# A change to a kernel

A Trainium2 kernel in Tile for eight cores. Each change is traced through the code before it is run; then its result is given, and at the end why.

## The inputs

From the reference program:

~~~python
kernel_name = 'mk_prb_d1_jaxref_r8_989fe9'
_drawn_inputs = setup_float32
def setup_float32(seed: int=0):
    np.random.seed(seed)
    _w = jnp.asarray
    def _L0_attn_setup():
        import jax, jax.numpy as jnp
        import numpy as np
        H = 16
        TOPK_RATIO = 0.05
        LN_EPS = 1e-05
        def _layernorm(t, gamma, beta):
            mu = t.mean(-1, keepdims=True)
            var = t.var(-1, keepdims=True)
            return (t - mu) * jax.lax.rsqrt(var + LN_EPS) * gamma + beta
        key = jax.random.key(0)
        ks = jax.random.split(key, 4)
        B, N, C = (2, 256, 128)
        x = jax.random.normal(ks[0], (B, N, C), dtype=jnp.float32)
        Wqkv = jax.random.normal(ks[1], (3 * C, C), dtype=jnp.float32) * (1.0 / np.sqrt(C))
        Wproj = jax.random.normal(ks[2], (C, C), dtype=jnp.float32) * (1.0 / np.sqrt(C))
        return {'x': x, 'Wqkv': Wqkv, 'bqkv': jnp.zeros((3 * C,), jnp.float32), 'q_gamma': jnp.ones((C // H,), jnp.float32), 'q_beta': jnp.zeros((C // H,), jnp.float32), 'k_gamma': jnp.ones((C // H,), jnp.float32), 'k_beta': jnp.zeros((C // H,), jnp.float32), 'alpha': jnp.full((H,), 0.5, jnp.float32), 'Wproj': Wproj, 'bproj': jnp.zeros((C,), jnp.float32)}
    _L0_attn_in = _L0_attn_setup()
    def _L0_ffn_setup():
        import jax, jax.numpy as jnp
        import numpy as np
        NUM_OPS, B, T, D = (8, 8, 64, 128)
        key = jax.random.key(0)
        k1, k2, k3, k4 = jax.random.split(key, 4)
        x = jax.random.normal(k1, (B, T, D), dtype=jnp.float32)
        W = jax.random.normal(k2, (NUM_OPS, D, D), dtype=jnp.float32) * 0.02
        b = jnp.zeros((NUM_OPS, D), dtype=jnp.float32)
        logits = 0.001 * jax.random.normal(k3, (NUM_OPS,), dtype=jnp.float32)
        u = jax.random.uniform(k4, (NUM_OPS,), dtype=jnp.float32, minval=1e-06, maxval=1.0 - 1e-06)
        return {'x': x, 'W': W, 'b': b, 'logits': logits, 'u': u}
    _L0_ffn_in = _L0_ffn_setup()
    _d = {'L0_attn_x': _L0_attn_in['x'], 'L0_attn_Wqkv': _L0_attn_in['Wqkv'], 'L0_attn_bqkv': _L0_attn_in['bqkv'], 'L0_attn_q_gamma': _L0_attn_in['q_gamma'], 'L0_attn_q_beta': _L0_attn_in['q_beta'], 'L0_attn_k_gamma': _L0_attn_in['k_gamma'], 'L0_attn_k_beta': _L0_attn_in['k_beta'], 'L0_attn_alpha': _L0_attn_in['alpha'], 'L0_attn_Wproj': _L0_attn_in['Wproj'], 'L0_attn_bproj': _L0_attn_in['bproj'], 'L0_ffn_W': _L0_ffn_in['W'], 'L0_ffn_b': _L0_ffn_in['b'], 'L0_ffn_logits': _L0_ffn_in['logits'], 'L0_ffn_u': _L0_ffn_in['u']}
    _x0 = _d['L0_attn_x']
    _d['L0_attn_x'] = jax.random.normal(jax.random.fold_in(jax.random.key(0), 1), (32, 256, 128), dtype=_x0.dtype)
    del _x0
    return _d
def setup_float32(seed=0):
    import zlib
    import numpy as np
    out = dict(_drawn_inputs(seed))
    spreads = {'L0_attn_bqkv': (0.0, 0.1),
     'L0_attn_q_gamma': (1.0, 0.2),
     'L0_attn_q_beta': (0.0, 0.1),
     'L0_attn_k_gamma': (1.0, 0.2),
     'L0_attn_k_beta': (0.0, 0.8),
     'L0_attn_alpha': (0.5, 0.6),
     'L0_attn_bproj': (0.0, 0.1),
     'L0_ffn_b': (0.0, 0.1)}
    factors = {}
    for name, (base, spread) in spreads.items():
        noise = np.random.default_rng([zlib.crc32(name.encode()), seed]).standard_normal(out[name].shape)
        drawn = base * np.exp(spread * noise) if base else spread * noise
        out[name] = jnp.asarray(drawn.astype(out[name].dtype))
    for name, factor in factors.items():
        out[name] = (out[name] * factor).astype(out[name].dtype)
    return out
def setup_inputs():
    return {k: jnp.asarray(v).astype(jnp.bfloat16) for k, v in setup_float32(0).items()}
~~~

## The kernel

This version passes the check below. Parts that the changes do not touch are left out, as marked.

~~~python
import numpy as np
import ml_dtypes
import concourse.bass as bass
from concourse import mybir
F32, F16, BF16, F32R, U16 = mybir.dt.float32, mybir.dt.float16, mybir.dt.bfloat16, mybir.dt.float32r, mybir.dt.uint16
ALU = mybir.AluOpType
AF = mybir.ActivationFunctionType
AX = mybir.AxisListType
NB = 4
SCALE = 1.0 / float(np.sqrt(8.0))
EPS = 1e-5
def input_shard_spec():
    return {"L0_attn_x": (("core_a", "core_b", "hbm"), None, None)}
def kernel(tc, ins, outs):
    nc = tc.nc
    V, A, G, T, S = nc.vector, nc.scalar, nc.gpsimd, nc.tensor, nc.sync
    x, out = ins["L0_attn_x"], outs[0]
    blk = (np.arange(128)[:, None] // 8 == np.arange(128)[None, :] // 8).astype(np.float32)
    eye = np.eye(128, dtype=np.float32)
    sel = np.zeros((128, 4, 128), np.float32)
    for g in range(4):
        for j in range(4):
# ... lines 23 to 33 left out
    with (
# ... lines 35 to 38 left out
        tc.tile_pool(name="dram", bufs=1, space=bass.MemoryType.DRAM) as dp,
    ):
        xts = [cp.tile([128, 2, 128], BF16, name=f"xt{b}") for b in range(NB)]
        S.dma_start(out=xts[0][:], in_=x[0].rearrange("(p t) c -> p t c", t=2))
        wq = cp.tile([128, 3, 128], BF16, name="wq")
        A.dma_start(out=wq[:], in_=ins["L0_attn_Wqkv"].rearrange("(s o) c -> o s c", s=3))
        k16 = cp.tile([128, 3, 128], F16, name="k16")
# ... lines 46 to 48 left out
        rw = cp.tile([1, 640], BF16, name="rw")
# ... lines 50 to 55 left out
        def row(nm, lo=0, n=None):
            a, m = off[nm]
            return rw[0:1, a + lo:a + lo + (m if n is None else n)]
        def load_row(eng, nm):
            eng.dma_start(out=row(nm), in_=ins[nm][:].unsqueeze(0))
        load_row(S, "L0_attn_bqkv")
        bavg = cp.tile([128, 128], F32R, name="bavg")
        for nm in ("L0_attn_k_gamma", "L0_attn_k_beta", "L0_attn_q_gamma", "L0_attn_q_beta"):
            load_row(S, nm)
        ksel = cp.tile([128, 2, 4, 128], F16, name="ksel")
# ... lines 66 to 68 left out
        wp_ = cp.tile([128, 128], BF16, name="wp_")
        S.dma_start(out=wp_[:], in_=ins["L0_attn_Wproj"][:, :])
        kexp = cp.tile([64, 512], F16, name="kexp")
# ... lines 72 to 75 left out
        fb = cp.tile([2, 128], BF16, name="fb")
        S.dma_start(out=fb[0:1], in_=ins["L0_attn_bproj"][:].unsqueeze(0))
        epst = cp.tile([128, 1], F32, name="epst")
        V.memset(epst[:], EPS)
        onec = cp.tile([128, 1], F32, name="onec")
        V.memset(onec[:], 1.0)
        e8 = cp.tile([128, 1], BF16, name="e8")
        V.memset(e8[:], 1e-8)
        ones = cp.tile([1, 256], BF16, name="ones")
        V.memset(ones[:], 1.0)
        ones2 = cp.tile([2, 128], BF16, name="ones2")
        V.memset(ones2[:], 1.0)
        KP = cp.tile([128, 4, 256], F16, name="KP")
        QP = [cp.tile([128, 4, 256], F16, name=f"QP{b}") for b in range(2)]
        QTM = [cp.tile([128, 2, 4, 4, 32], F16, name=f"QTM{b}") for b in range(2)]
        VP = [cp.tile([128, 2, 16, 9], BF16, name=f"VP{b}") for b in range(NB)]
        KE = [[cp.tile([128, 4, 256], F16, name=f"KE{b}{g}") for g in range(4)] for b in range(2)]
        KT = [[cp.tile([128, 4, 256], F16, name=f"KT{b}{g}") for g in range(4)] for b in range(2)]
        KD = [[cp.tile([128, 4, 128], F16, name=f"KD{b}{g}") for g in range(4)] for b in range(2)]
        KN = cp.tile([128, 4, 128], F16, name="KN")
        B8 = [cp.tile([128, 2, 4, 9], F32, name=f"B8{b}") for b in range(3)]
        for t_ in B8:
            V.memset(t_[:], 3.0e38)
        idr = cp.tile([128, 2, 128], F32R, name="idr")
        def zero(t_):
            G.memset(t_[:].rearrange("p j n -> p (j n)").bitcast(F32), 0.0)
        def zero_set(b):
            G.memset(QTM[b][:], 0.0)
            for k in (1, 2, 3) if b else (0,):
                G.memset(VP[k][:], 1.0)
            if b:
                zero(QP[b])
            for ts_ in (KD, KE, KT):
                for t_ in ts_[b]:
                    zero(t_)
                yield
        def set_rows(b, keys):
            for g in range(4):
                t_, (lo, n, i) = keys[b][g], (13, 1, 5) if keys is KE else (8, 5, 0)
                S.dma_start(out=t_[32 * g + lo:32 * g + lo + n], in_=ck16[i:i + n, :].rearrange("r (j n) -> r j n", j=4))
        for _ in zero_set(0):
# ... lines 117 to 119 left out
        wqk = cp.tile([128, 256], F16, name="wqk")
        bqk = cp.tile([128, 2], BF16, name="bqk")
        bqc = cp.tile([128, 2], F32, name="bqc")
        bqr = cp.tile([1, 256], F16, name="bqr")
        wv = cp.tile([128, 128], BF16, name="wv")
        gb = cp.tile([128, 4], F32, name="gb")
        pw = pp.tile([128, 512], F32, name="pw", tag="st", bufs=4)
        pc = pp.tile([128, 16], F32, name="pc", tag="st", bufs=4)
        rx = cp.tile([1, 4, 16, 8], BF16, name="rx")
        def first_consts():
            T.matmul(pw[:, 0:128], lhsT=wq[:, 0, :], rhs=cmat, start=True, stop=True)
            T.matmul(pw[:, 128:256], lhsT=wq[:, 1, :], rhs=cmat, start=True, stop=True)
            T.matmul(pw[:, 256:384], lhsT=wq[:, 2, :], rhs=ident, start=True, stop=True)
            for i in range(2):
                T.matmul(pc[:, i:i + 1], lhsT=row("L0_attn_bqkv", 128 * i, 128), rhs=ones[0:1, 0:1], start=True, stop=True)
            A.copy(out=wqk[:], in_=pw[:, 0:256])
            A.copy(out=bqk[:], in_=pc[:, 0:2])
        def more_consts():
            T.matmul(pc[:, 8:10], lhsT=cmat, rhs=bqk[:], start=True, stop=True)
            A.copy(out=bqc[:], in_=pc[:, 8:10])
            A.activation(bavg[:], bmask, AF.Copy, scale=0.125)
            V.tensor_copy(rx[:], row("L0_attn_q_gamma", 0, 32).rearrange("p (i d) -> p i d", i=4).unsqueeze(2).to_broadcast([1, 4, 16, 8]))
        def gain_consts():
            for i in range(4):
                T.matmul(pc[:, 2 + i:3 + i], lhsT=rx[0:1, i].rearrange("p a d -> p (a d)"), rhs=ones[0:1, 0:1], start=True, stop=True)
            V.tensor_copy(gb[:], pc[:, 2:6])
        def more_consts2():
            for i, c in enumerate((1.0, -1.0)):
                A.activation(idr[:, i, :], ident, AF.Copy, scale=c)
            A.copy(out=wv[:], in_=pw[:, 256:384])
            pb = pp.tile([1, 256], F32, name="pb", tag="sc", bufs=3)
            for i in range(2):
                T.matmul(pb[:, 128 * i:128 * i + 128], lhsT=bqk[:, i:i + 1], rhs=cmat, start=True, stop=True)
            A.copy(out=bqr[:], in_=pb[:])
        late = {}
        def late_consts():
            pw2 = pp.tile([128, 512], F32, name="ms", tag="st", bufs=4)
            T.matmul(pw2[:, 0:128], lhsT=wp_[:], rhs=ident, start=True, stop=True)
            wpt = cp.tile([128, 128], F32, name="wpt")
            A.copy(out=wpt[:], in_=pw2[:, 0:128])
            al = cp.tile([128, 6], F32, name="al")
            ax = cp.tile([1, 16, 8], BF16, name="ax")
            G.tensor_copy(ax[:], row("L0_attn_alpha").unsqueeze(2).to_broadcast([1, 16, 8]))
            yield 3
            pa = pp.tile([128, 32], F32, name="pa", tag="st", bufs=4)
            T.matmul(pa[:, 0:1], lhsT=ax[:].rearrange("p a d -> p (a d)"), rhs=ones[0:1, 0:1], start=True, stop=True)
            T.matmul(pa[:, 8:16], lhsT=ones[:, 0:128], rhs=row("L0_ffn_logits"), start=True, stop=True)
            T.matmul(pa[:, 16:24], lhsT=ones[:, 0:128], rhs=row("L0_ffn_u"), start=True, stop=True)
            lu = cp.tile([128, 2, 8], F32, name="lu")
            A.copy(out=lu[:].rearrange("p a b -> p (a b)"), in_=pa[:, 8:24])
            alb = cp.tile([128, 1], F32, name="alb")
            A.copy(out=alb[:], in_=pa[:, 0:1])
            yield 2
            A.activation(al[:, 0:1], alb[:], AF.Abs)
            A.activation(al[:, 2:3], alb[:], AF.Sign)
            A.activation(al[:, 1:2], al[:, 0:1], AF.Exp, scale=-1.0)
            lnu = cp.tile([128, 8], F32, name="lnu")
            A.activation(lnu[:], lu[:, 1, :], AF.Ln)
            yield 2
            lm = cp.tile([128, 8], F32, name="lm")
            V.max(out=lm[:], in_=lu[:, 0, :])
            yield 2
            A.activation(al[:, 3:4], al[:, 1:2], AF.Ln, bias=onec[:])
            A.activation(al[:, 3:4], al[:, 3:4], AF.Exp, scale=-1.0)
            el = cp.tile([128, 8], F32, name="el")
            A.activation(el[:], lu[:, 0, :], AF.Exp, bias=lm[:, 0:1], scale=-1.0)
            yield 2
            G.tensor_scalar(al[:, 3:4], al[:, 3:4], -0.5, al[:, 2:3], op0=ALU.add, op1=ALU.mult)
            G.tensor_scalar(al[:, 4:5], al[:, 3:4], 1.0, 0.5, op0=ALU.mult, op1=ALU.add)
            G.tensor_scalar(al[:, 5:6], al[:, 3:4], -1.0, 0.5, op0=ALU.mult, op1=ALU.add)
            for i, nm in ((4, "wpa"), (5, "wpn")):
                late[nm] = cp.tile([128, 128], BF16, name=nm)
                G.tensor_scalar(late[nm][:], wpt[:], al[:, i:i + 1], 1.0, op0=ALU.mult, op1=ALU.mult)
            sc = cp.tile([128, 8], F32, name="sc")
            G.tensor_tensor(sc[:], el[:], lnu[:], op=ALU.mult)
            yield 6
            sm = cp.tile([128, 8], F32, name="sm")
            V.max(out=sm[:], in_=sc[:])
            si = cp.tile([128, 8], mybir.dt.uint32, name="si")
            V.max_index(out=si[:], in_max=sm[:], in_values=sc[:])
            yield
            idx = S.value_load(si[0:1, 0:1], min_val=0, max_val=7)
            wf = cp.tile([128, 128], BF16, name="wf")
            S.dma_start(out=wf[:], in_=ins["L0_ffn_W"][bass.ds(idx, 1)].rearrange("o d e -> d (o e)"))
            S.dma_start(out=fb[1:2], in_=ins["L0_ffn_b"][bass.ds(idx, 1), :])
            late.update(wf=wf)
        st = {}
        every = [cp.tile([128, 8, 256], BF16, name=f"every{b}") for b in range(NB)]
        def fill_keys(b, dst):
            for g in range(4):
                st[b]["fill"](dst[b % 2][g], g, 0, 256, 512)
        def moments(b):
            mv = st.setdefault(b, {})["mv"] = cp.tile([128, 2, 2], F32, name=f"mv{b}")
            bs = bp.tile([128, 2, 6], F32, name="bs")
            for t in range(2):
                V.bn_stats(out=bs[:, t, :], in_=xts[b][:, t, :])
            for t in range(2):
                V.bn_aggr(out=mv[:, t, :], in_=bs[:, t, :])
        def prologue(b):
# ... lines 219 to 221 left out
            W = 1 if E0 else 2
# ... lines 223 to 228 left out
            rs = bp.tile([128, 2], F32, name="rs")
# ... lines 230 to 232 left out
            xn = bp.tile([128, 2, 128], F16, name="xn")
            for t in range(2):
                (V if E0 else G).tensor_scalar(xn[:, t, :], xt[:, t, :], mv[:, t, 0:1], rs[:, t:t + 1], op0=ALU.subtract, op1=ALU.mult)
            yield W if b < 2 else 3
            pt = pp.tile([128, 2, 128], F16, name="pt", tag="st", bufs=4)
            xnT = s["xnT"] = bp.tile([128, 256], F16, name="xnT", bufs=4)
            for t in range(2):
                T.transpose(pt[:, t, :], xn[:, t, :], ident)
            A.copy(out=xnT[:], in_=pt[:])
            yield W
            q3 = bp.tile([128, 640], F16, name="q3")
            qk = q3[:, 0:512].rearrange("p (i n) -> p i n", i=2)
            def affine(eng, i):
                eng.tensor_scalar(qk[:, i, :], qn[:, i, :], gb[:, i:i + 1], gb[:, 2 + i:3 + i], op0=ALU.mult, op1=ALU.add)
            if E0:
                pqs, sqs, pvs, rqs, qns = {}, {}, {}, {}, {}
                for i in (1, 0):
                    pqs[i] = pp.tile([128, 256], F32, name="pq", tag="st", bufs=4)
                    T.matmul(pqs[i][:], lhsT=wqk[:, 128 * i:128 * i + 128], rhs=xnT[:], start=True, stop=True)
                for i in (1, 0):
                    sqs[i] = bp.tile([128, 256], F32R, name=f"sq{i}", bufs=1)
                    A.activation(sqs[i][:], pqs[i][:], AF.Square, bias=bqc[:, i:i + 1])
                yield W
                for i in (1, 0):
                    pvs[i] = pp.tile([128, 256], F32, name="pv", tag="sc", bufs=3)
                    T.matmul(pvs[i][:], lhsT=bavg[:], rhs=sqs[i][:], start=True, stop=True)
                for i in (1, 0):
                    rqs[i] = bp.tile([128, 256], F32, name=f"rq{i}", bufs=1)
                    A.activation(rqs[i][:], pvs[i][:], AF.Ln, bias=epst[:])
                    A.activation(rqs[i][:], rqs[i][:], AF.Exp, scale=-0.5)
                yield W
                for i in (1, 0):
                    qns[i] = bp.tile([128, 256], F32, name=f"qn{i}", bufs=1)
                    V.scalar_tensor_tensor(qns[i][:], pqs[i][:], bqc[:, i:i + 1], rqs[i][:], op0=ALU.add, op1=ALU.mult)
                    V.tensor_scalar(qk[:, i, :], qns[i][:], gb[:, i:i + 1], gb[:, 2 + i:3 + i], op0=ALU.mult, op1=ALU.add)
                yield W
            else:
                pq = pp.tile([128, 2, 256], F32, name="pq", tag="st", bufs=4)
                sq = bp.tile([128, 2, 256], F32R, name="sq", bufs=1)
                rq = bp.tile([128, 2, 256], F32, name="rq", bufs=1)
                qn = bp.tile([128, 2, 256], F32, name="qn", bufs=1)
                qc = bp.tile([128, 2, 256], F32, name="qc", bufs=1)
                for i in (1, 0):
                    T.matmul(pq[:, i, :], lhsT=wqk[:, 128 * i:128 * i + 128], rhs=xnT[:], start=True, stop=False)
                    T.matmul(pq[:, i, :], lhsT=bqr[:, 128 * i:128 * i + 128], rhs=ones[:], start=False, stop=True)
                A.activation(sq[:], pq[:], AF.Square)
                A.copy(out=qc[:], in_=pq[:])
                yield W
                pv = pp.tile([128, 2, 256], F32, name="pv", tag="st", bufs=4)
                for i in (1, 0):
                    T.matmul(pv[:, i, :], lhsT=bavg[:], rhs=sq[:, i, :], start=True, stop=True)
                A.activation(rq[:], pv[:], AF.Ln, bias=epst[:])
                A.activation(rq[:], rq[:], AF.Exp, scale=-0.5)
                yield W
# ... lines 287 to 291 left out
                    yield 1
                yield W - 1
            def pad_out(i, j0, n, eng=A):
                pz = pp.tile([128, 2, 256], F32, name="pz", tag="st", bufs=4)
                for k in range(n):
                    T.matmul(pz[:, k, :], lhsT=ksel[:, 1 - i, j0 + k, :], rhs=qk[:, i, :], start=True, stop=True)
                dst = (KP if i else QP[0])[:, j0:j0 + n, :]
                if i:
                    A.copy(out=dst, in_=pz[:, 0:n, :])
                elif eng is V:
                    V.tensor_copy(dst, pz[:, 0:n, :])
                else:
                    A.copy(out=dst, in_=pz[:, 0:n, :])
            def negate(eng, j0, n):
                eng.tensor_scalar(KN[:, j0:j0 + n, :], KP[:, j0:j0 + n, 0:128], -1.0, 1.0, op0=ALU.mult, op1=ALU.mult)
            def spread(first):
                if first:
                    for g in range(4):
                        lo = 32 * g
                        S.dma_start(out=KD[0][g][lo:lo + 8], in_=KP[lo:lo + 8, :, 128:256])
                        S.dma_start(out=KD[0][g][lo + 16:lo + 24], in_=KN[lo:lo + 8])
                for g in range(4):
                    lo = 32 * g
                    S.dma_start(out=(KE if first else KT)[0][g][lo:lo + 8], in_=KP[lo:lo + 8])
# ... lines 316 to 332 left out
            else:
                D = dp.tile([128, 640], F16, name=f"D{b}")
                S.dma_start(out=D[:], in_=q3[:])
                def fill(dst, g, lo, c0, c1):
                    S.dma_start(out=dst[32 * g + lo:32 * g + lo + 8],
                                in_=D[32 * g:32 * g + 32, c0:c1].rearrange("(j d) n -> d j n", j=4))
# ... lines 339 to 351 left out
                else:
                    yield 5 if b == 2 else 2
            yield W1
            ptk = pp.tile([128, 2, 2, 128], F16, name="ptk", tag="st", bufs=4)
            for t in range(2):
                for i in range(2):
                    T.transpose(ptk[:, t, i, :], qk[:, i, 128 * t:128 * t + 128], ident)
            qtm = QTM[b % 2]
            tks = bp.tile([128, 2, 2, 128], F16, name="tks")
            A.copy(out=tks[:], in_=ptk[:])
            yield W3
            for t in range(2):
                G.tensor_copy(qtm[:, t, :, :, 0:8].rearrange("p j g d -> p g j d"),
                              tks[:, t, 0, :].rearrange("p (g j d) -> p g j d", g=4, j=4))
            mx = bp.tile([128, 64], F16, name="mx")
            V.tensor_reduce(mx[:], tks[:].rearrange("p t i (h d) -> p (t i h) d", d=8), axis=AX.X, op=ALU.max)
            yield W1
            pmx = pp.tile([64, 128], F16, name="pmx", tag="st", bufs=4)
            T.transpose(pmx[:], mx[:], ident)
            mxT = bp.tile([64, 128], F16, name="mxT")
            A.copy(out=mxT[:], in_=pmx[:])
            pvv = pp.tile([128, 2, 128], F32, name="pvv", tag="st", bufs=4)
            for t in range(2):
                T.matmul(pvv[:, t, :], lhsT=xnT[:, 128 * t:128 * t + 128], rhs=wv[:], start=True, stop=False)
                T.matmul(pvv[:, t, :], lhsT=ones[:, 0:128], rhs=row("L0_attn_bqkv", 256, 128), start=False, stop=True)
            vp = VP[b]
            s["vp"] = True
            A.copy(out=vp[:, :, :, 0:8], in_=pvv[:].rearrange("p t (h d) -> p t h d", d=8))
            yield 2
            pls = pp.tile([128, 2, 2, 128], F32, name="pls", tag="st", bufs=4)
            for t in range(2):
                T.matmul(pls[:, t].rearrange("p i c -> p (i c)"), lhsT=mxT[:], rhs=kexp[:, 256 * t:256 * t + 256], start=True, stop=False, skip_group_check=True)
                for i in range(2):
                    T.matmul(pls[:, t, i, :], lhsT=qk[:, i, 128 * t:128 * t + 128], rhs=ident, start=False, stop=True, skip_group_check=True)
            ex = bp.tile([128, 2, 2, 128], F16, name="ex")
            A.activation(ex[:], pls[:], AF.Exp)
            yield 2
            sk = bp.tile([128, 2, 16], F32, name="sk")
            h4 = bp.tile([128, 2, 16, 4], F32, name="h4", bufs=1)
            h2 = bp.tile([128, 2, 16, 2], F32, name="h2", bufs=1)
            exk = ex[:, :, 1, :].rearrange("p t (h d) -> p t h d", d=8)
            G.tensor_tensor(h4[:], exk[:, :, :, 0:4], exk[:, :, :, 4:8], op=ALU.add)
            G.tensor_tensor(h2[:], h4[:, :, :, 0:2], h4[:, :, :, 2:4], op=ALU.add)
            G.tensor_tensor(sk[:], h2[:, :, :, 0], h2[:, :, :, 1], op=ALU.add)
            pe = pp.tile([128, 2, 128], F16, name="pe", tag="st", bufs=4)
            for t in range(2):
                T.transpose(pe[:, t, :], ex[:, t, 0, :], ident)
            eqT = bp.tile([128, 256], F16, name="eqT")
            A.copy(out=eqT[:], in_=pe[:])
            yield W3
            A.activation(sk[:], sk[:], AF.Ln)
            A.activation(sk[:], sk[:], AF.Exp, scale=-1.0)
            yield W1
            kf = bp.tile([128, 2, 16, 8], F16, name="kf")
            for t in range(2):
                G.tensor_tensor(kf[:, t], ex[:, t, 1, :].rearrange("p (h d) -> p h d", d=8),
                                sk[:, t, :].unsqueeze(2).to_broadcast([128, 16, 8]), op=ALU.mult)
            yield W3
            pkv = pp.tile([128, 144], F32, name="pkv", tag="st", bufs=4)
            for t in range(2):
                T.matmul(pkv[:], lhsT=kf[:, t].rearrange("p h d -> p (h d)"), rhs=vp[:, t].rearrange("p h d -> p (h d)"), start=(t == 0), stop=(t == 1))
            kvs = bp.tile([128, 16, 9], F32, name="kvs")
            A.copy(out=kvs[:].rearrange("p h d -> p (h d)"), in_=pkv[:])
            yield W1
            kvb = bp.tile([128, 128], BF16, name="kvb")
            ks = bp.tile([128, 1], F32, name="ks")
            ksb = bp.tile([128, 128], F16, name="ksb")
            G.tensor_scalar(ks[:], kvs[:, 0, 8:9], 1.0, 1e-6, op0=ALU.mult, op1=ALU.add)
            G.tensor_tensor(kvb[:].rearrange("p (h d) -> p h d", d=8), kvs[:, :, 0:8], bmask.rearrange("p (h d) -> p h d", d=8), op=ALU.mult)
            G.tensor_scalar(ksb[:], bmask, ks[:], 1.0, op0=ALU.mult, op1=ALU.mult)
            yield W3
            pl = pp.tile([128, 2, 256], F32, name="pl", tag="st", bufs=4)
            T.matmul(pl[:, 0, :], lhsT=kvb[:], rhs=eqT[:], start=True, stop=True)
            T.matmul(pl[:, 1, :], lhsT=ksb[:], rhs=eqT[:], start=True, stop=True)
            rl = bp.tile([128, 256], F32, name="rl", bufs=1)
            A.activation(rl[:], pl[:, 1, :], AF.Ln)
            A.activation(rl[:], rl[:], AF.Exp, scale=-1.0)
            pls = bp.tile([128, 256], F32, name="pls", bufs=1)
            A.copy(out=pls[:], in_=pl[:, 0, :])
            yield 2
            ol = s["ol"] = bp.tile([128, 256], BF16, name="ol", bufs=3)
            G.tensor_tensor(ol[:], pls[:], rl[:], op=ALU.mult)
        U = {}
        NU = 4 * NB
        NH = 4 * NU
        def pairs(n):
            u, g = divmod(n, 4)
            if u == NU - 1:
                return [(g // 2, g % 2 * 2 + k) for k in range(2)]
            return [(0, g), (1, g)]
        def diff(n, cnt=2):
            if n < 8 and cnt == 2:
                diff(n, 1)
                diff(n + 1, 1)
                return
            pd = pp.tile([128, 2, 2, 128], F32, name="dd", tag="st", bufs=4)
            for k in range(cnt):
                u = (n + k) // 4
                b, j = divmod(u, 4)
                for h, (t, g) in enumerate(pairs(n + k)):
                    q, lo = QP[b % 2][:, j, 128 * t:128 * t + 128], 32 * g
                    if cnt == 1:
                        T.matmul(pd[:, k, h, :], lhsT=q[lo:lo + 8], rhs=KP[lo:lo + 8, j, 128:256], start=True, stop=False, skip_group_check=True)
                        T.matmul(pd[:, k, h, :], lhsT=q[lo:lo + 8], rhs=KN[lo:lo + 8, j, :], start=False, stop=True, skip_group_check=True)
                    else:
                        T.matmul(pd[:, k, h, :], lhsT=q, rhs=KD[b % 2][g][:, j, :], start=True, stop=True, skip_group_check=True)
            r = wp.tile([128, cnt, 2, 128], F32R, name=f"r{cnt}", bufs=4)
            A.activation(r[:], pd[:, 0:cnt], AF.Relu)
            for k in range(cnt):
                U["r", n + k] = r[:, k]
        def scores(n):
            u, g = divmod(n, 4)
            b, j = divmod(u, 4)
            if g == 0:
                U[u] = dict(m8=wp.tile([128, 2, 4, 16], F32, name="m8"), es={})
            ps = U[u]["ps", g] = pp.tile([128, 2, 256], F32, name="sc", tag="sc", bufs=3)
            for h, (t, g) in enumerate(pairs(n)):
                q, lo = QP[b % 2][:, j, 128 * t:128 * t + 128], 32 * g
                if u < 2:
                    T.matmul(ps[:, h, :], lhsT=q[lo:lo + 8], rhs=KP[lo:lo + 8, j, :], start=(h == 0), stop=(n < 2), skip_group_check=True)
                else:
                    T.matmul(ps[:, h, :], lhsT=q, rhs=KE[b % 2][g][:, j, :], start=(h == 0), stop=False, skip_group_check=True)
            r = U.pop(("r", n), None)
            for i in range(2 if r is not None else 0):
                T.matmul(ps[:, :, 128 * i:128 * i + 128], lhsT=idr[:, i, :], rhs=r, start=False, stop=True, skip_group_check=True)
        def topk(n, other=()):
# ... lines 478 to 482 left out
            s2 = wp.tile([128, 2, w], F32, name=f"s2{w}", bufs=2 if full else 4)
# ... lines 484 to 501 left out
        def stats(u, t0=0, t1=2):
# ... lines 503 to 506 left out
            mn = wp.tile([128, n, 2, 7], F32, name="mn")
# ... lines 508 to 513 left out
            vw = wp.tile([128, t1 - t0, 4, 2], F32, name="vw")
# ... lines 515 to 520 left out
        def stats_t(u, t0=0, t1=2):
            b, j = divmod(u, 4)
            qtm = QTM[b % 2]
            n = t1 - t0
            pqa = pp.tile([128, n, 128], F16, name="pqa", tag="st", bufs=4)
            for t in range(t0, t1):
                T.transpose(pqa[:, t - t0, :], qtm[:, t, j].rearrange("p g r -> p (g r)"), ident)
            qa = U[u]["qa", t0] = wp.tile([128, 128 * n], F16, name=f"qa{n}", bufs=3 if n == 2 else 2)
            A.copy(out=qa[:], in_=pqa[:].rearrange("p t n -> p (t n)"))
        def keys_by_queries(n, dst, keys):
            u, g = divmod(n, 4)
            b, j = divmod(u, 4)
            for h, (t, g) in enumerate(pairs(n)):
                kp = keys[b % 2][g][:, j, :]
                if u == NU - 1:
                    for mh in range(2):
                        T.matmul(dst[:, h, 128 * mh:128 * mh + 128], lhsT=kp[:, 128 * mh:128 * mh + 128], rhs=U[u]["qa", t][:], start=True, stop=True)
                else:
                    T.matmul(dst[:, h, :], lhsT=kp[:, 128 * h:128 * h + 128], rhs=U[u]["qa", 0][:], start=True, stop=True)
        def wexp(n):
            u, g = divmod(n, 4)
            pE = pp.tile([128, 2, 256], F32, name="st", tag="st", bufs=4)
            keys_by_queries(n, pE, KE)
            e = wp.tile([128, 2, 256], F16, name="e", bufs=16)
            A.activation(e[:], pE[:], AF.Exp, scale=SCALE)
            U[u]["es"][g] = [e]
        def wsel_(n, on_dve, tag="st"):
            u, g = divmod(n, 4)
            pT = pp.tile([128, 2, 256], F32, name=tag, tag=tag, bufs=4 if tag == "st" else 3)
            keys_by_queries(n, pT, KT)
            em = wp.tile([128, 2, 256], F16, name="em", bufs=12)
            e = U[u]["es"][g][0]
            if on_dve:
                V.scalar_tensor_tensor(em[:], pT[:], 0.0, e[:], op0=ALU.is_ge, op1=ALU.mult)
            else:
                sg = wp.tile([128, 2, 256], U16, name="sg", bufs=6)
                A.activation(sg[:], pT[:], AF.Sign)
                G.tensor_tensor(em[:].bitcast(U16), e[:].bitcast(U16), sg[:], op=ALU.mult)
            U[u]["es"][g].append(em)
        def av_mm(n, passes=(0, 1)):
# ... lines 561 to 563 left out
            if "av" not in st[b]:
                st[b]["av"] = pp.tile([128, 2, 16, 9], F32, name="av", tag="av", bufs=1)
                st[b]["first"] = True
            av, es = st[b]["av"], U[u]["es"][g]
            for k in passes:
                for h, (t, gg) in enumerate(pairs(n)):
                    head = 4 * gg + j
                    for mh in range(2):
# ... lines 572 to 574 left out
                            lhsT, tt = es[k][:, mh, 128 * h:128 * h + 128], h
                        if n >= NH - 2:
                            if "last" not in st[b]:
                                st[b]["last"] = pp.tile([128, 4, 9], F32, name="avl", tag="st", bufs=4)
                                st[b]["first"] = True
                            at = st[b]["last"][:, gg, :]
                        else:
                            at = av[:, tt, head, :]
                        dst, rhs = (at, VP[b][:, mh, head, :]) if k else (at[:, 8:9], e8[:])
                        T.matmul(dst, lhsT=lhsT, rhs=rhs, start=st[b].pop("first", False), stop=k == 1 and mh == 1, skip_group_check=True)
        def epilogue(b, cc):
            s = st[b]
            tail = b == NB - 1
            pf = None
            def proj_pre():
                nonlocal pf
                pf = pp.tile([128, 2, 128], F32, name="pf", tag="st", bufs=4)
                for t in range(2):
                    T.matmul(pf[:, t, :], lhsT=s["xnT"][:, 128 * t:128 * t + 128], rhs=late["wf"][:], start=(t == 0), stop=False, skip_group_check=True)
                    T.matmul(pf[:, t, :], lhsT=ident, rhs=xts[b][:, t, :], start=False, stop=False, skip_group_check=True)
                    T.matmul(pf[:, t, :], lhsT=ones2[:], rhs=fb[:], start=False, stop=b >= NB - 2, skip_group_check=True)
            def linear(dst, t, start):
                T.matmul(dst, lhsT=s["ol"][:, 128 * t:128 * t + 128], rhs=late["wpn"][:], start=start, stop=False, skip_group_check=True)
            def send(fin):
                sender(b, cc, fin)
            if b >= NB - 2:
                proj_pre()
                pre = bp.tile([128, 2, 128], F32, name="pre")
# ... lines 603 to 605 left out
            rd = bp.tile([128, 2, 16], F32, name="rd", bufs=1)
            o1 = bp.tile([128, 2, 16, 8], BF16, name="o1", bufs=1)
            oT = bp.tile([128, 2, 128], BF16, name="oT")
            fin = bp.tile([128, 2, 128], BF16, name="fin")
            def recip(t0, t1):
                A.activation(rd[:, t0:t1], av[:, t0:t1, :, 8], AF.Ln)
                A.activation(rd[:, t0:t1], rd[:, t0:t1], AF.Exp, scale=-1.0)
            def turn(po, t, dst):
                T.matmul(dst, lhsT=o1[:, t].rearrange("p h d -> p (h d)"), rhs=ident, start=True, stop=True, skip_group_check=True)
            if tail:
                avj, rdj, o1j = (x_.rearrange("p t (g j) d -> p t g j d", j=4) for x_ in (av[:], rd[:].unsqueeze(3), o1[:]))
                parts = ((0, slice(0, 4)), (1, slice(0, 3)))
                for t, js in parts:
                    r_ = rdj[:, t, :, js, 0]
                    A.activation(r_, avj[:, t, :, js, 8], AF.Ln)
                    A.activation(r_, r_, AF.Exp, scale=-1.0)
                yield
                avl = s["last"]
                pfs = [pp.tile([128, 128], F32, name="pf", tag="st", bufs=4) for _ in range(2)]
                for t in range(2):
                    linear(pfs[t][:], t, True)
                yield
                for t, js in parts:
                    V.tensor_tensor(o1j[:, t, :, js], avj[:, t, :, js, 0:8], rdj[:, t, :, js].to_broadcast([128, 4, js.stop, 8]), op=ALU.mult)
                V.reciprocal(rdj[:, 1, :, 3, 0], avl[:, :, 8])
                V.tensor_tensor(o1j[:, 1, :, 3], avl[:, :, 0:8], rdj[:, 1, :, 3].to_broadcast([128, 4, 8]), op=ALU.mult)
                for t in range(2):
                    po = pp.tile([128, 128], F32, name="po", tag="st", bufs=4)
                    turn(None, t, po[:])
                    A.copy(out=oT[:, t], in_=po[:])
                for t in range(2):
                    T.matmul(pfs[t][:], lhsT=oT[:, t], rhs=late["wpa"][:], start=False, stop=True, skip_group_check=True)
                    V.tensor_tensor(fin[:, t], pfs[t][:], pre[:, t], op=ALU.add)
                send(fin)
                return
            recip(0, 2)
            an = bp.tile([128, 2, 16, 8], F32, name="an", bufs=1)
            A.copy(out=an[:], in_=av[:, :, :, 0:8])
            yield
            G.tensor_tensor(o1[:], an[:], rd[:].unsqueeze(3).to_broadcast([128, 2, 16, 8]), op=ALU.mult)
            yield
            yield
            po = pp.tile([128, 2, 128], F32, name="po", tag="st", bufs=4)
            for t in range(2):
                turn(po, t, po[:, t])
            A.copy(out=oT[:], in_=po[:])
            yield
            if b == NB - 2:
                pf = pp.tile([128, 2, 128], F32, name="pf", tag="st", bufs=4)
            else:
                proj_pre()
            for t in range(2):
                linear(pf[:, t, :], t, b == NB - 2 and t == 0)
                T.matmul(pf[:, t, :], lhsT=oT[:, t], rhs=late["wpa"][:], start=False, stop=True, skip_group_check=True)
            if b == NB - 2:
                yield
                V.tensor_tensor(fin[:], pf[:], pre[:], op=ALU.add)
            else:
                A.copy(out=fin[:], in_=pf[:])
            send(fin)
        def sender(b, cc, fin):
            cc.remote_dma_broadcast_einops(every[b][:], fin[:].rearrange("p t c -> p (t c)"), remote_sem=cc.sems[b], repeat="R p f -> S p R f")
            cc.wait_inc(cc.sems[b], 16, acquire=[every[b][:]])
            S.dma_start(out=out.rearrange("(r b) (p t) c -> b p r (t c)", b=NB, t=2)[b], in_=every[b][:])
        LU = NU - 1
# ... lines 671 to 686 left out
        ):
            pro0, pro1 = prologue(0), prologue(1)
            for k in range(9):
# ... lines 690 to 701 left out
                if k == 8:
                    scores(1)
                    diff(2)
            diff(4)
            gens = [[pro0, 0], [pro1, 0], [zero_set(1), 0]]
            for i in range(NH):
                u, g = divmod(i, 4)
                if i + 2 < NH:
                    scores(i + 2)
                for b in (2, 3):
                    if i == 16 * b - 27:
                        gens.append([prologue(b), i])
# ... lines 714 to 795 left out
~~~

## The check

Each version is built for the chip and then run in the instruction-level simulator with its race detector on. The run must end, and the outputs must be finite and agree with the reference within bounds. A version can fail by a data race, a semaphore race, a deadlock, NaN or inf, wrong values, a read of memory that it has not written, or a refusal by the build. The simulator fills memory that was never written with NaN and refuses most reads of bytes that still belong to an earlier tile. Tile gives a tile its slot at its first write; tiles of one tag take their slots in the order in which the code first writes them, while other ready work may be reordered; a deadlock over slots is found when the kernel is built.

## Change 1, to the kernel above

~~~diff
--- before.py
+++ after.py
@@ -123,8 +123,8 @@
         bqr = cp.tile([1, 256], F16, name="bqr")
         wv = cp.tile([128, 128], BF16, name="wv")
         gb = cp.tile([128, 4], F32, name="gb")
-        pw = pp.tile([128, 512], F32, name="pw", tag="st", bufs=4)
-        pc = pp.tile([128, 16], F32, name="pc", tag="st", bufs=4)
+        pw = pp.tile([128, 512], F32, name="pw", tag="st", bufs=3)
+        pc = pp.tile([128, 16], F32, name="pc", tag="st", bufs=3)
         rx = cp.tile([1, 4, 16, 8], BF16, name="rx")
         def first_consts():
             T.matmul(pw[:, 0:128], lhsT=wq[:, 0, :], rhs=cmat, start=True, stop=True)
@@ -147,13 +147,13 @@
             for i, c in enumerate((1.0, -1.0)):
                 A.activation(idr[:, i, :], ident, AF.Copy, scale=c)
             A.copy(out=wv[:], in_=pw[:, 256:384])
-            pb = pp.tile([1, 256], F32, name="pb", tag="sc", bufs=3)
+            pb = pp.tile([1, 256], F32, name="pb", tag="sc", bufs=4)
             for i in range(2):
                 T.matmul(pb[:, 128 * i:128 * i + 128], lhsT=bqk[:, i:i + 1], rhs=cmat, start=True, stop=True)
             A.copy(out=bqr[:], in_=pb[:])
         late = {}
         def late_consts():
-            pw2 = pp.tile([128, 512], F32, name="ms", tag="st", bufs=4)
+            pw2 = pp.tile([128, 512], F32, name="ms", tag="st", bufs=3)
             T.matmul(pw2[:, 0:128], lhsT=wp_[:], rhs=ident, start=True, stop=True)
             wpt = cp.tile([128, 128], F32, name="wpt")
             A.copy(out=wpt[:], in_=pw2[:, 0:128])
@@ -161,7 +161,7 @@
             ax = cp.tile([1, 16, 8], BF16, name="ax")
             G.tensor_copy(ax[:], row("L0_attn_alpha").unsqueeze(2).to_broadcast([1, 16, 8]))
             yield 3
-            pa = pp.tile([128, 32], F32, name="pa", tag="st", bufs=4)
+            pa = pp.tile([128, 32], F32, name="pa", tag="st", bufs=3)
             T.matmul(pa[:, 0:1], lhsT=ax[:].rearrange("p a d -> p (a d)"), rhs=ones[0:1, 0:1], start=True, stop=True)
             T.matmul(pa[:, 8:16], lhsT=ones[:, 0:128], rhs=row("L0_ffn_logits"), start=True, stop=True)
             T.matmul(pa[:, 16:24], lhsT=ones[:, 0:128], rhs=row("L0_ffn_u"), start=True, stop=True)
@@ -234,7 +234,7 @@
             for t in range(2):
                 (V if E0 else G).tensor_scalar(xn[:, t, :], xt[:, t, :], mv[:, t, 0:1], rs[:, t:t + 1], op0=ALU.subtract, op1=ALU.mult)
             yield W if b < 2 else 3
-            pt = pp.tile([128, 2, 128], F16, name="pt", tag="st", bufs=4)
+            pt = pp.tile([128, 2, 128], F16, name="pt", tag="st", bufs=3)
             xnT = s["xnT"] = bp.tile([128, 256], F16, name="xnT", bufs=4)
             for t in range(2):
                 T.transpose(pt[:, t, :], xn[:, t, :], ident)
@@ -247,14 +247,14 @@
             if E0:
                 pqs, sqs, pvs, rqs, qns = {}, {}, {}, {}, {}
                 for i in (1, 0):
-                    pqs[i] = pp.tile([128, 256], F32, name="pq", tag="st", bufs=4)
+                    pqs[i] = pp.tile([128, 256], F32, name="pq", tag="st", bufs=3)
                     T.matmul(pqs[i][:], lhsT=wqk[:, 128 * i:128 * i + 128], rhs=xnT[:], start=True, stop=True)
                 for i in (1, 0):
                     sqs[i] = bp.tile([128, 256], F32R, name=f"sq{i}", bufs=1)
                     A.activation(sqs[i][:], pqs[i][:], AF.Square, bias=bqc[:, i:i + 1])
                 yield W
                 for i in (1, 0):
-                    pvs[i] = pp.tile([128, 256], F32, name="pv", tag="sc", bufs=3)
+                    pvs[i] = pp.tile([128, 256], F32, name="pv", tag="sc", bufs=4)
                     T.matmul(pvs[i][:], lhsT=bavg[:], rhs=sqs[i][:], start=True, stop=True)
                 for i in (1, 0):
                     rqs[i] = bp.tile([128, 256], F32, name=f"rq{i}", bufs=1)
@@ -267,7 +267,7 @@
                     V.tensor_scalar(qk[:, i, :], qns[i][:], gb[:, i:i + 1], gb[:, 2 + i:3 + i], op0=ALU.mult, op1=ALU.add)
                 yield W
             else:
-                pq = pp.tile([128, 2, 256], F32, name="pq", tag="st", bufs=4)
+                pq = pp.tile([128, 2, 256], F32, name="pq", tag="st", bufs=3)
                 sq = bp.tile([128, 2, 256], F32R, name="sq", bufs=1)
                 rq = bp.tile([128, 2, 256], F32, name="rq", bufs=1)
                 qn = bp.tile([128, 2, 256], F32, name="qn", bufs=1)
@@ -278,7 +278,7 @@
                 A.activation(sq[:], pq[:], AF.Square)
                 A.copy(out=qc[:], in_=pq[:])
                 yield W
-                pv = pp.tile([128, 2, 256], F32, name="pv", tag="st", bufs=4)
+                pv = pp.tile([128, 2, 256], F32, name="pv", tag="st", bufs=3)
                 for i in (1, 0):
                     T.matmul(pv[:, i, :], lhsT=bavg[:], rhs=sq[:, i, :], start=True, stop=True)
                 A.activation(rq[:], pv[:], AF.Ln, bias=epst[:])
@@ -292,7 +292,7 @@
                     yield 1
                 yield W - 1
             def pad_out(i, j0, n, eng=A):
-                pz = pp.tile([128, 2, 256], F32, name="pz", tag="st", bufs=4)
+                pz = pp.tile([128, 2, 256], F32, name="pz", tag="st", bufs=3)
                 for k in range(n):
                     T.matmul(pz[:, k, :], lhsT=ksel[:, 1 - i, j0 + k, :], rhs=qk[:, i, :], start=True, stop=True)
                 dst = (KP if i else QP[0])[:, j0:j0 + n, :]
@@ -352,7 +352,7 @@
                 else:
                     yield 5 if b == 2 else 2
             yield W1
-            ptk = pp.tile([128, 2, 2, 128], F16, name="ptk", tag="st", bufs=4)
+            ptk = pp.tile([128, 2, 2, 128], F16, name="ptk", tag="st", bufs=3)
             for t in range(2):
                 for i in range(2):
                     T.transpose(ptk[:, t, i, :], qk[:, i, 128 * t:128 * t + 128], ident)
@@ -366,11 +366,11 @@
             mx = bp.tile([128, 64], F16, name="mx")
             V.tensor_reduce(mx[:], tks[:].rearrange("p t i (h d) -> p (t i h) d", d=8), axis=AX.X, op=ALU.max)
             yield W1
-            pmx = pp.tile([64, 128], F16, name="pmx", tag="st", bufs=4)
+            pmx = pp.tile([64, 128], F16, name="pmx", tag="st", bufs=3)
             T.transpose(pmx[:], mx[:], ident)
             mxT = bp.tile([64, 128], F16, name="mxT")
             A.copy(out=mxT[:], in_=pmx[:])
-            pvv = pp.tile([128, 2, 128], F32, name="pvv", tag="st", bufs=4)
+            pvv = pp.tile([128, 2, 128], F32, name="pvv", tag="st", bufs=3)
             for t in range(2):
                 T.matmul(pvv[:, t, :], lhsT=xnT[:, 128 * t:128 * t + 128], rhs=wv[:], start=True, stop=False)
                 T.matmul(pvv[:, t, :], lhsT=ones[:, 0:128], rhs=row("L0_attn_bqkv", 256, 128), start=False, stop=True)
@@ -378,7 +378,7 @@
             s["vp"] = True
             A.copy(out=vp[:, :, :, 0:8], in_=pvv[:].rearrange("p t (h d) -> p t h d", d=8))
             yield 2
-            pls = pp.tile([128, 2, 2, 128], F32, name="pls", tag="st", bufs=4)
+            pls = pp.tile([128, 2, 2, 128], F32, name="pls", tag="st", bufs=3)
             for t in range(2):
                 T.matmul(pls[:, t].rearrange("p i c -> p (i c)"), lhsT=mxT[:], rhs=kexp[:, 256 * t:256 * t + 256], start=True, stop=False, skip_group_check=True)
                 for i in range(2):
@@ -393,7 +393,7 @@
             G.tensor_tensor(h4[:], exk[:, :, :, 0:4], exk[:, :, :, 4:8], op=ALU.add)
             G.tensor_tensor(h2[:], h4[:, :, :, 0:2], h4[:, :, :, 2:4], op=ALU.add)
             G.tensor_tensor(sk[:], h2[:, :, :, 0], h2[:, :, :, 1], op=ALU.add)
-            pe = pp.tile([128, 2, 128], F16, name="pe", tag="st", bufs=4)
+            pe = pp.tile([128, 2, 128], F16, name="pe", tag="st", bufs=3)
             for t in range(2):
                 T.transpose(pe[:, t, :], ex[:, t, 0, :], ident)
             eqT = bp.tile([128, 256], F16, name="eqT")
@@ -407,7 +407,7 @@
                 G.tensor_tensor(kf[:, t], ex[:, t, 1, :].rearrange("p (h d) -> p h d", d=8),
                                 sk[:, t, :].unsqueeze(2).to_broadcast([128, 16, 8]), op=ALU.mult)
             yield W3
-            pkv = pp.tile([128, 144], F32, name="pkv", tag="st", bufs=4)
+            pkv = pp.tile([128, 144], F32, name="pkv", tag="st", bufs=3)
             for t in range(2):
                 T.matmul(pkv[:], lhsT=kf[:, t].rearrange("p h d -> p (h d)"), rhs=vp[:, t].rearrange("p h d -> p (h d)"), start=(t == 0), stop=(t == 1))
             kvs = bp.tile([128, 16, 9], F32, name="kvs")
@@ -420,7 +420,7 @@
             G.tensor_tensor(kvb[:].rearrange("p (h d) -> p h d", d=8), kvs[:, :, 0:8], bmask.rearrange("p (h d) -> p h d", d=8), op=ALU.mult)
             G.tensor_scalar(ksb[:], bmask, ks[:], 1.0, op0=ALU.mult, op1=ALU.mult)
             yield W3
-            pl = pp.tile([128, 2, 256], F32, name="pl", tag="st", bufs=4)
+            pl = pp.tile([128, 2, 256], F32, name="pl", tag="st", bufs=3)
             T.matmul(pl[:, 0, :], lhsT=kvb[:], rhs=eqT[:], start=True, stop=True)
             T.matmul(pl[:, 1, :], lhsT=ksb[:], rhs=eqT[:], start=True, stop=True)
             rl = bp.tile([128, 256], F32, name="rl", bufs=1)
@@ -444,7 +444,7 @@
                 diff(n, 1)
                 diff(n + 1, 1)
                 return
-            pd = pp.tile([128, 2, 2, 128], F32, name="dd", tag="st", bufs=4)
+            pd = pp.tile([128, 2, 2, 128], F32, name="dd", tag="st", bufs=3)
             for k in range(cnt):
                 u = (n + k) // 4
                 b, j = divmod(u, 4)
@@ -464,7 +464,7 @@
             b, j = divmod(u, 4)
             if g == 0:
                 U[u] = dict(m8=wp.tile([128, 2, 4, 16], F32, name="m8"), es={})
-            ps = U[u]["ps", g] = pp.tile([128, 2, 256], F32, name="sc", tag="sc", bufs=3)
+            ps = U[u]["ps", g] = pp.tile([128, 2, 256], F32, name="sc", tag="sc", bufs=4)
             for h, (t, g) in enumerate(pairs(n)):
                 q, lo = QP[b % 2][:, j, 128 * t:128 * t + 128], 32 * g
                 if u < 2:
@@ -522,7 +522,7 @@
             b, j = divmod(u, 4)
             qtm = QTM[b % 2]
             n = t1 - t0
-            pqa = pp.tile([128, n, 128], F16, name="pqa", tag="st", bufs=4)
+            pqa = pp.tile([128, n, 128], F16, name="pqa", tag="st", bufs=3)
             for t in range(t0, t1):
                 T.transpose(pqa[:, t - t0, :], qtm[:, t, j].rearrange("p g r -> p (g r)"), ident)
             qa = U[u]["qa", t0] = wp.tile([128, 128 * n], F16, name=f"qa{n}", bufs=3 if n == 2 else 2)
@@ -539,14 +539,14 @@
                     T.matmul(dst[:, h, :], lhsT=kp[:, 128 * h:128 * h + 128], rhs=U[u]["qa", 0][:], start=True, stop=True)
         def wexp(n):
             u, g = divmod(n, 4)
-            pE = pp.tile([128, 2, 256], F32, name="st", tag="st", bufs=4)
+            pE = pp.tile([128, 2, 256], F32, name="st", tag="st", bufs=3)
             keys_by_queries(n, pE, KE)
             e = wp.tile([128, 2, 256], F16, name="e", bufs=16)
             A.activation(e[:], pE[:], AF.Exp, scale=SCALE)
             U[u]["es"][g] = [e]
         def wsel_(n, on_dve, tag="st"):
             u, g = divmod(n, 4)
-            pT = pp.tile([128, 2, 256], F32, name=tag, tag=tag, bufs=4 if tag == "st" else 3)
+            pT = pp.tile([128, 2, 256], F32, name=tag, tag=tag, bufs=3 if tag == "st" else 4)
             keys_by_queries(n, pT, KT)
             em = wp.tile([128, 2, 256], F16, name="em", bufs=12)
             e = U[u]["es"][g][0]
@@ -575,7 +575,7 @@
                             lhsT, tt = es[k][:, mh, 128 * h:128 * h + 128], h
                         if n >= NH - 2:
                             if "last" not in st[b]:
-                                st[b]["last"] = pp.tile([128, 4, 9], F32, name="avl", tag="st", bufs=4)
+                                st[b]["last"] = pp.tile([128, 4, 9], F32, name="avl", tag="st", bufs=3)
                                 st[b]["first"] = True
                             at = st[b]["last"][:, gg, :]
                         else:
@@ -588,7 +588,7 @@
             pf = None
             def proj_pre():
                 nonlocal pf
-                pf = pp.tile([128, 2, 128], F32, name="pf", tag="st", bufs=4)
+                pf = pp.tile([128, 2, 128], F32, name="pf", tag="st", bufs=3)
                 for t in range(2):
                     T.matmul(pf[:, t, :], lhsT=s["xnT"][:, 128 * t:128 * t + 128], rhs=late["wf"][:], start=(t == 0), stop=False, skip_group_check=True)
                     T.matmul(pf[:, t, :], lhsT=ident, rhs=xts[b][:, t, :], start=False, stop=False, skip_group_check=True)
@@ -621,7 +621,7 @@
                     A.activation(r_, r_, AF.Exp, scale=-1.0)
                 yield
                 avl = s["last"]
-                pfs = [pp.tile([128, 128], F32, name="pf", tag="st", bufs=4) for _ in range(2)]
+                pfs = [pp.tile([128, 128], F32, name="pf", tag="st", bufs=3) for _ in range(2)]
                 for t in range(2):
                     linear(pfs[t][:], t, True)
                 yield
@@ -630,7 +630,7 @@
                 V.reciprocal(rdj[:, 1, :, 3, 0], avl[:, :, 8])
                 V.tensor_tensor(o1j[:, 1, :, 3], avl[:, :, 0:8], rdj[:, 1, :, 3].to_broadcast([128, 4, 8]), op=ALU.mult)
                 for t in range(2):
-                    po = pp.tile([128, 128], F32, name="po", tag="st", bufs=4)
+                    po = pp.tile([128, 128], F32, name="po", tag="st", bufs=3)
                     turn(None, t, po[:])
                     A.copy(out=oT[:, t], in_=po[:])
                 for t in range(2):
@@ -645,13 +645,13 @@
             G.tensor_tensor(o1[:], an[:], rd[:].unsqueeze(3).to_broadcast([128, 2, 16, 8]), op=ALU.mult)
             yield
             yield
-            po = pp.tile([128, 2, 128], F32, name="po", tag="st", bufs=4)
+            po = pp.tile([128, 2, 128], F32, name="po", tag="st", bufs=3)
             for t in range(2):
                 turn(po, t, po[:, t])
             A.copy(out=oT[:], in_=po[:])
             yield
             if b == NB - 2:
-                pf = pp.tile([128, 2, 128], F32, name="pf", tag="st", bufs=4)
+                pf = pp.tile([128, 2, 128], F32, name="pf", tag="st", bufs=3)
             else:
                 proj_pre()
             for t in range(2):
@@ -706,8 +706,9 @@
             gens = [[pro0, 0], [pro1, 0], [zero_set(1), 0]]
             for i in range(NH):
                 u, g = divmod(i, 4)
-                if i + 2 < NH:
-                    scores(i + 2)
+                for m in (2, 3) if i == 0 else (3,):
+                    if i + m < NH:
+                        scores(i + m)
                 for b in (2, 3):
                     if i == 16 * b - 27:
                         gens.append([prologue(b), i])
~~~

### Trace

1. Hunks in diff order.
 - `pw`, `pc`: tag "st" ring 4→3.
 - `pb`: tag "sc" ring 3→4.
 - `pw2`, `pa`, `pt`, E0 `pq`: "st" 4→3.
 - E0 `pv`: "sc" 3→4.
 - Other `pq`/`pv`, `pz`, `ptk`, `pmx`, `pvv`, `pls`, `pe`, `pkv`, `pl`, `dd`: "st" 4→3.
 - `scores`: "sc" 3→4.
 - `pqa`, `wexp`: "st" 4→3.
 - `wsel_`: `bufs=3 if tag == "st" else 4`.
 - `avl`, all `pf`, both `po`: "st" 4→3.
 - Main loop: `for m in (2, 3) if i == 0 else (3,)`, so `scores` runs three halves ahead instead of two.

2. PSUM space. Each tile takes at least one bank. The largest, `[128, 2, 256]` F32, is 2048 bytes, one bank. Before: 4 + 3 + 1 (`av`, 2·16·9·4 = 1152 bytes) = 8. After: 3 + 4 + 1 = 8. The Trainium skill's PSUM page gives 8 banks per partition, so it fits exactly. Every printed "st" now says 3 and every "sc" says 4; `wsel_` swaps both arms of its conditional.

3. Loop coverage. i=0: `scores(2)`, `scores(3)`. i=1: `scores(4)`. Middle, i=30: `scores(33)`. Last: NH=64, i=60 gives `scores(63)`; i=61 gives 64, refused by `i + m < NH`. Halves 0 and 1 come before the loop (`scores(1)` is printed). Each half is computed once, in order, so `U[u] = dict(...)` at g == 0 still precedes g = 1..3.

4. Does a score tile still find a slot? At i=0 halves 0, 1, 2, 3 can be live: four tiles for four slots. At i=1 `scores(4)` needs half 0 released by its `topk`. This is the old relation (three live, lead two) shifted by one. `topk` is partly left out; its printed tiles come from `wp`, and no printed line makes it need a later "sc" tile.

5. Does `scores(n)` still find its `r`? `U.pop(("r", n), None)` would silently skip the two `idr` matmuls if `diff(n)` had not yet been traced. Before the loop, `diff(2)` splits into 2 and 3, and `diff(4)` into 4 and 5. So i=0 (2, 3), i=1 (4) and i=2 (5) are served. i=3 now wants 6, formerly wanted at i=4. The in-loop `diff` calls are left out. Since `diff` takes two halves per call and the last preloop call covers 4 and 5, a regular two-step rhythm would issue 6 and 7 by i=2; only a call placed at i=3 would be late. No printed line shows that placement, so this stays a residual risk.

6. Operands for the earlier `scores`. For u < 2 it reads `QP[0][:, j]` and `KP[..., j, :]`. The preloop `diff(4)` already reads j=1 of QP and KP, so halves 4 to 7 read data already written in code order. For u=2, `scores(8)` moves to i=5 and reads `KE[0][g][:, 2]`. `spread(first)` sends KD and then KE in one call, and `diff(8)` must have KD first, so KE is filled with it. For batches 1 to 3, `scores(16b)` moves from i=16b−2 to 16b−3: 13, 29, 45. `QP` is needed by `diff(16b)`, which is earlier still. KE comes from `fill_keys`, whose calls are left out; a fill traced exactly in iteration 16b−3 would now follow its reader. Nothing printed places it there: `prologue(2)` joins at i=5, `prologue(3)` at i=21, each 24 iterations ahead.

7. Overwrites in the other direction: `QP[0]` rewritten for batch 2 must follow `scores(15)`, now at i=12 instead of 13. The read moves earlier, which widens that margin. Tile orders the accesses in trace order, so no race arises.

8. Three "st" slots at start. `pw` and `pc` are held from `first_consts`. `pt` takes the third slot and frees it after `A.copy(out=xnT[:], in_=pt[:])`. `pqs[1]` takes it. Does `pqs[0]` block for ever? `pw` is released by `A.copy(out=wv[:], in_=pw[:, 256:384])`, and `pc` by `V.tensor_copy(gb[:], pc[:, 2:6])`; the matmuls for both read only weights, constants, `rx`, `bqk` and rows. These write no new "st" tile, so they may be scheduled ahead of the blocked write. `pqs[1]` can also go on its own: `sqs[1]`, `pvs[1]` on "sc", `rqs[1]`, then `scalar_tensor_tensor`. Delay only.

9. Later prologue tiles. Non-E0 `pq` is read by Square and `qc` copy at once, so it does not hold while `pv` waits. `ptk`, `pmx`, `pvv`, `pls`, `pe`, `pkv`, `pl`, `pqa`, `pz` each end in an evacuation needing no later "st" tile.

10. `dd` against `r`. Preloop `r1` tiles are 2, 3, 4, 5: four slots. `diff(6)` needs `scores(2)` done; its `dd` holds a "st" slot meanwhile, `dd` 7 a second. `scores(2)` and `scores(3)` need only "sc" slots, which at four are free without any "st" tile. No cycle. With `r2`, the fifth tile waits on scores eight halves back, traced earlier.

11. `wexp`/`wsel_`: `pE` may wait on an `e` slot (16) and `pT` on an `em` slot (12). Both wait for `av_mm` of older halves, whose "st" tiles were first written earlier. `av` (one slot) is released by `recip` and `an`, which need no "st" tile.

12. The tail, the tightest place. `avl` holds one "st" slot from the first `av_mm` with n ≥ 62. `pfs` takes two, held until the final `V.tensor_tensor(fin[:, t], ...)`. That is three of three. Then `po` needs one. `avl` is last read by `V.tensor_tensor(o1j[:, 1, :, 3], avl[...])`, which needs only `rdj` and finished `av_mm`, not `po`. So `po` 0 takes the slot of `avl`; `po` 1 takes it after `A.copy(out=oT[:, 0])`. Then both `wpa` matmuls run and `pfs` is released. No cycle among printed lines.

13. Would a "st" tile between `pfs` and the last read of `avl` close a cycle? A `wsel_(63)` on "st" traced after `pfs` would: it would need a slot held by `avl`, which would need that very `em`. The old ring had one spare. The driver is left out; `wsel_` has a `tag` argument allowing "sc" there, and `scores` has ended by i=60. The printed code does not place such a write.

14. `pf` of the other epilogues: for b=2 `linear` and `wpa` follow `oT`, whose `po` is earlier; `proj_pre` waits on `wf`, whose chain uses only the earlier `pa`. Released in order.

15. Weighing: the bank total stays at eight, score slots match the new lead, and no printed line makes a cycle. The riskiest new access is `po` with three slots taken, closed by the `o1j[:, 1, :, 3]` read of `avl`. Left-out driver placements (late `diff` or `fill_keys`, a late "st" `wsel_`) remain as wrong values or deadlock risks. The forecast is a pass.

Verdict before the run: it passes the check (chance of passing: 70 in 100).

### Result

The version deadlocked.

~~~text
concourse.bass_interp.DeadlockException: Deadlock detected!
Tile pq_267 (needed by I-268, InstMatmult from kernel.py::251) is waiting for a slot of tag 'st' of pool 'ps' (bufs=3); all of that tag's slots are held by pc_219, pq_265, pw_218.
If the tiles on a line above must be live at the same time, raise bufs= for their tag or give some of them another tag.
Core 0, ins I-272, InstActivation from kernel.py::254 deadlocked waiting for instruction I-268, InstMatmult from kernel.py::251 to complete in instruction I-272
Core 0, ins I-274, InstMatmult from kernel.py::258 deadlocked waiting for instruction I-268, InstMatmult from kernel.py::251 to start in instruction I-274
Core 0, ins I-276, InstMatmult from kernel.py::258 deadlocked waiting for instruction I-272, InstActivation from kernel.py::254 to complete in instruction I-276
Core 0, ins I-276, InstMatmult from kernel.py::258 deadlocked waiting for instruction I-274, InstMatmult from kernel.py::258 to start in instruction I-276
Core 0, ins I-278, InstActivation from kernel.py::261 deadlocked waiting for instruction I-274, InstMatmult from kernel.py::258 to complete in instruction I-278
Core 0, ins I-278, InstActivation from kernel.py::261 deadlocked waiting for instruction I-272, InstActivation from kernel.py::254 to start in instruction I-278
Core 0, ins I-279, InstActivation from kernel.py::262 deadlocked waiting for instruction I-278, InstActivation from kernel.py::261 to complete in instruction I-279
Core 0, ins I-281, InstActivation from kernel.py::261 deadlocked waiting for instruction I-276, InstMatmult from kernel.py::258 to complete in instruction I-281
Core 0, ins I-281, InstActivation from kernel.py::261 deadlocked waiting for instruction I-279, InstActivation fr
~~~

## Trying a fix

`pq_267`, first written by I-268 at line 251, finds the three "st" slots held by `pw_218`, `pc_219` and `pq_265`. It is `pqs[0]`; `pq_265` is `pqs[1]`, kept until the `scalar_tensor_tensor` into `qns[1]`. That needs `pvs[1]`, whose matmul I-274 waits for I-268 to start, and the second Square, I-272, waits for its data. Thus step 8's bypass is not available. `pw` and `pc` last until the copies into `wv` and `gb`, likely queued later. Four tiles must live at once; cutting "st" to 3 on the `pw` and `pc` lines set it off. The message is cut after I-281. A repair can take startup tiles off "st"; "sc" has four slots and no scores yet. In the tail `avl` and both `pfs` also fill the ring, so one `pfs` moves too.

~~~diff
--- before.py
+++ after.py
@@ -124,6 +124,6 @@
         wv = cp.tile([128, 128], BF16, name="wv")
         gb = cp.tile([128, 4], F32, name="gb")
-        pw = pp.tile([128, 512], F32, name="pw", tag="st", bufs=3)
-        pc = pp.tile([128, 16], F32, name="pc", tag="st", bufs=3)
+        pw = pp.tile([128, 512], F32, name="pw", tag="sc", bufs=4)
+        pc = pp.tile([128, 16], F32, name="pc", tag="sc", bufs=4)
         rx = cp.tile([1, 4, 16, 8], BF16, name="rx")
         def first_consts():
@@ -622,5 +622,5 @@
                 yield
                 avl = s["last"]
-                pfs = [pp.tile([128, 128], F32, name="pf", tag="st", bufs=3) for _ in range(2)]
+                pfs = [pp.tile([128, 128], F32, name="pf", tag=tg, bufs=nb) for tg, nb in (("st", 3), ("sc", 4))]
                 for t in range(2):
                     linear(pfs[t][:], t, True)
~~~

Both `pq` tiles fit in "st" with one slot spare. `pw`, `pc` and the two `pv` fill "sc" exactly; `pb` follows the `wv` copy that frees `pw`, and scores follow the `gb` copy. Banks remain 3 + 4 + 1 = 8. The split `pfs` leaves each tail ring the free slots it had before the change. The left-out driver could still hide another "st" wait or a `diff` traced too late for the longer lead; a pass is somewhat more likely. Chance of passing: 66 in 100.

The patched version was refused by the build.

~~~text
(TensorTensor: I-719)Source Kernel "test_kernel:timed_kernel"File "kernel.py",line 558 [ERROR] [NCC_EBIR039] Integer operation mult with dtype uint16 not supported on Pool engine - This operation/dtype combination is not supported on Pool engine. Bitwise ops (and, or, xor, not) are only supported on DVE for 32-bit integers. abs_value_int is a unary op and not valid for TensorTensor.
~~~

### A second try, on top of the first

The first deadlock is gone, and the build now shows a second fault, in a line that neither the change nor the first patch touched. I-719, line 558 in `wsel_`, is `G.tensor_tensor(em[:].bitcast(U16), e[:].bitcast(U16), sg[:], op=ALU.mult)`: an integer multiply with uint16, which NCC_EBIR039 refuses on Pool. The code multiplies the bits of `e` by a uint16 Sign result, evidently 1 for a positive and 0 for a negative one. A repair must supply the same mask in a floating dtype. With `sg` in F16, Sign leaves -1, 0 or 1, so a plain product would negate unselected weights; Relu on ACT turns -1 into 0. Pool can then multiply F16 by F16. This keeps the split between engines and the size of `sg`; no other printed Pool line works on U16.

~~~diff
--- before.py
+++ after.py
@@ -554,7 +554,8 @@
                 V.scalar_tensor_tensor(em[:], pT[:], 0.0, e[:], op0=ALU.is_ge, op1=ALU.mult)
             else:
-                sg = wp.tile([128, 2, 256], U16, name="sg", bufs=6)
+                sg = wp.tile([128, 2, 256], F16, name="sg", bufs=6)
                 A.activation(sg[:], pT[:], AF.Sign)
-                G.tensor_tensor(em[:].bitcast(U16), e[:].bitcast(U16), sg[:], op=ALU.mult)
+                A.activation(sg[:], sg[:], AF.Relu)
+                G.tensor_tensor(em[:], e[:], sg[:], op=ALU.mult)
             U[u]["es"][g].append(em)
         def av_mm(n, passes=(0, 1)):
~~~

The Pool product becomes a floating one, a kind the kernel already uses for `kf`, and Relu already runs on ACT in `diff`. F16 takes the same two bytes as U16, and a mask of 0 or 1 leaves `e` exact while `e` is finite. The new risks are an infinite `e` giving NaN against a zero, and a later fault in the left-out driver. The first looks remote, since `wsel_` multiplies in floating point on the other branch too; a pass is likely. Chance of passing: 77 in 100.

The patched version passed the check.

The run confirms that the deadlock and the refusal at line 558 are both gone; the patched version was not run on a chip. The patch cures both faults for the check and keeps the rings of 3 and 4 and the longer lead. It gives up two startup places in "sc" and adds a scalar instruction to each `wsel_` call off DVE. No run tested the `pfs` hunk alone. The second try's "A repair must supply the same mask in a floating dtype" says too much: the DVE branch of `wsel_` uses no mask tile and no uint16 multiply, so it was another possible repair.

## Why change 1 failed

What decides is that in this build each engine's instructions kept their order behind a blocked one; it is read from the message's waits "to start". The calls that trace the copies into `wv` and `gb` are in the left-out lines, so that these copies come too late is inferred from the message, which still lists `pw` and `pc` as holders. The Trainium skill's PSUM page agrees that matmuls start in program order. Before the change the fourth slot held `pqs[0]`, so nothing on the tensor engine was blocked and the later releases could run.

The second fault has its own rule, which the build states: a Pool multiply in uint16 is not supported. The ring sizes play no part in it. The kernel before the change contains the same line and is given as passing, and no message shows why the line was refused only here. The float mask keeps the old choice for finite `e`: a positive `pT` keeps it, and zero or a negative one drops it.

On a chip. The build stops while the instructions are being ordered, so no program exists and nothing reaches a chip.

The trace in hindsight. Step 8 found the right four tiles and closed them wrongly. It said `pqs[1]` "can also go on its own", and that the matmuls releasing `pw` and `pc` "may be scheduled ahead of the blocked write". Both assume that tensor instructions overtake a blocked one. Both `pq` matmuls stand before either `pv` matmul on the same engine, so "Delay only." is false. The "sc" tag of `pvs` gives a free slot but no way past the queue. The readers of `pw` and `pc` needed the same engine-order check.

Steps 12 and 15 consequently named the wrong tightest place: the tail was not where the three slots first ran out. Step 15's "no printed line makes a cycle" rested on step 8 and fell with it. The residual doubts about late `diff` or `fill_keys` placement did not cause this stop; the patched version passed with the same ring sizes and lead. It says less about step 13's late `wsel_` on "st", because it also moved one `pfs` tile out of that ring. The trace did not look at the dtype in `wsel_`, a line outside the change that the build refused later.

To carry over. When a PSUM ring shrinks, count the long-lived setup tiles together with each burst of first writes. For a full ring, follow every release through its engine's order, and where that order is fixed, as under `tc.manual_schedule`, do not count on an instruction passing a blocked one on the same engine.
